# A change to a kernel

A Trainium2 kernel in raw Bass. Each change is traced through the code before it is run; then its result is given, and at the end why.

## The inputs

From the reference program:

~~~python
kernel_name = 'mk_seq_postln_d1_jaxref_r4_80aa3b'
~~~

The reference program's inputs, by name, type and shape:

~~~text
L0_attn_x: float32 [8, 512, 256]
L0_attn_ln1_w: float32 [256]
L0_attn_ln1_b: float32 [256]
L0_attn_Wqk: float32 [64, 256]
L0_attn_bqk: float32 [64]
L0_attn_Wv: float32 [512, 256]
L0_attn_bv: float32 [512]
L0_attn_Wg: float32 [512, 256]
L0_attn_bg: float32 [512]
L0_attn_Wo: float32 [256, 512]
L0_attn_bo: float32 [256]
L0_attn_ln2_w: float32 [256]
L0_attn_ln2_b: float32 [256]
L0_attn_gamma: float32 [4, 64]
L0_attn_beta: float32 [4, 64]
L0_attn_pos_emb: float32 [65]
L0_ffn_Wfc_s: float32 [256, 1024]
L0_ffn_bfc_s: float32 [1024]
L0_ffn_Wproj_s: float32 [1024, 256]
L0_ffn_bproj_s: float32 [256]
L0_ffn_Wr: float32 [256, 8]
L0_ffn_Wfc: float32 [8, 256, 1024]
L0_ffn_bfc: float32 [8, 1024]
L0_ffn_Wproj: float32 [8, 1024, 256]
L0_ffn_bproj: float32 [8, 256]
~~~

## The kernel

This version passes the check below. Parts that the changes do not touch are left out, as marked.

~~~python
from contextlib import ExitStack
import numpy as np
import concourse.bass as bass
from concourse import mybir
F32 = mybir.dt.float32
F32R = mybir.dt.float32r
BF16 = mybir.dt.bfloat16
I32 = mybir.dt.int32
U32 = mybir.dt.uint32
ALU = mybir.AluOpType
ACT = mybir.ActivationFunctionType
AX = mybir.AxisListType.X
P = 128
B, T, D = 8, 512, 256
N = B * T
QK = 64
E = 512
G = 64
MAX_REL = 32
HID = 1024
NE = 8
KD = D // P
KE = E // P
KH = HID // P
TT = T // P
NT = N // P
S = 512
ST = S // P
HS = S // 2
HT = HS // P
SHARED = N // S
FIRST = SHARED - 4
UNITS = (2 * N - NE) // HS + NE
BIG = (UNITS - NE) // 2
SMALL = UNITS - 2 * BIG
assert SMALL >= NE
ROUTED = BIG + SMALL
assert ROUTED % 2 == 0
SLOTS = UNITS * HS
COLS = SLOTS // P
# ... lines 41 to 45 left out
BQK, GQ, GK, BQ, BK, L1W, L1B, BG = 0, 2, 4, 6, 8, 10, 12, 14
NVEC = 18
def is_int(n):
    return isinstance(n, int)
def size(r, small):
    return HT if (r >= BIG if is_int(r) else small) else ST
def tiles(r, small):
# ... lines 53 to 58 left out
class Links:
    def __init__(self, engine, sem):
        self.engine, self.sem, self.base, self.k, self.loop = engine, sem, 0, 0, None
# ... lines 62 to 65 left out
    def total(self):
        return self.base + self.k
# ... lines 68 to 94 left out
def build(nc, a, out):
    ctx = ExitStack()
    def sem(name):
        return ctx.enter_context(nc.semaphore(name))
# ... lines 99 to 101 left out
    with ctx:
        keep = lambda n, s, t: ctx.enter_context(nc.sbuf_tensor("k_" + n, s, t))
# ... lines 104 to 113 left out
        xTh, xTl = [keep(f"xT{p}", [P, KD, T], F32R) for p in "hl"]
        uh = keep("uh", [P, KE, T], F32R)
        ld_xT = [sem(f"parts_loaded{i}") for i in range(2)]
        fc_mm, h_ev, hh_rd, hl_rd, pj_mm = (sem(n) for n in ("fc_product", "h_ready", "hh_ready", "hl_ready", "proj_product"))
        bank = [ctx.enter_context(nc.psum_tensor(f"bank{i}", [P, 512], F32)) for i in range(8)]
        attention(nc, a, locals())
        experts(nc, a, out, locals())
def attention(nc, a, shared):
    ident, ones2, logits = (shared[k] for k in ("ident", "ones2", "logits"))
    wstage, wfc1, wpj1, bpj_raw, bpj = (shared[k] for k in ("wstage", "wfc1", "wpj1", "bpj_raw", "bpj"))
    xTh, xTl, uh, ld_xT = (shared[k] for k in ("xTh", "xTl", "uh", "ld_xT"))
    fc_mm, h_ev, hh_rd, hl_rd, pj_mm, bank = (shared[k] for k in ("fc_mm", "h_ev", "hh_rd", "hl_rd", "pj_mm", "bank"))
    bfc, SHW = shared["bfc"], shared["SHW"]
    XHL, X1D, RES = (shared[k] for k in ("XHL", "X1D", "RES"))
    with ExitStack() as ctx:
        sb = lambda n, s, t=F32: ctx.enter_context(nc.sbuf_tensor("s_" + n, s, t))
        sem = lambda n: ctx.enter_context(nc.semaphore(n))
        pair = lambda n, s: [sb(n + p, s, F32R) for p in "hl"]
        vec = sb("vec", [P, NVEC])
# ... lines 133 to 143 left out
        x_in = sb("x_in", [P, TT, D])
        x_res = sb("x_res", [P, TT, D])
        xn = sb("xn", [P, TT, D])
        xT = sb("xT", [P, KD, T])
# ... lines 148 to 162 left out
        st = sb("st", [P, 2 * TT, 6])
        mean = sb("mean", [P, 2 * TT])
        var, rs, tmp = sb("var", [P, 2 * TT]), sb("rs", [P, 2 * TT]), sb("tmp", [P, 2 * TT])
        half = sb("half", [P, 2 * TT], I32)
# ... lines 167 to 170 left out
        raw_o = raw[:, 2560:3584].rearrange("p (k n) -> p k n", k=KE)
        e_h = [xT[:, k, :] for k in range(KD)]
        e_hh, e_hl = ([w[i][:, k, :] for i in range(2) for k in range(KD)] for w in (wg, wv))
        raw_bv, raw_bo = raw[0:BR, 3584:3584 + E], shared["bpj_raw"][1 - SHW]
# ... lines 175 to 180 stand in the diff
        dve_own, scale_rd = sem("vector_own"), sem("scales_ready")
        xn_ready, xT_mm, xT_ev, xTh_rd, xTl_rd = (sem(n) for n in ("xn_ready", "xT_transposed", "xT_evacuated", "xTh_ready", "xTl_ready"))
        v_mm, v_ev, q_mm, q_ev, qkr_rd, heads_rd = (sem(n) for n in ("v_product", "v_ready", "qk_product", "qk_ready", "qk_roped", "heads_ready"))
        o_mm, o_ev, g_mm, g_ev = (sem(n) for n in ("o_product", "o_evacuated", "gate_product", "gate_ready"))
# ... lines 185 to 193 left out
        x_view = a["x"].rearrange("(b t p) d -> b p t d", b=B, p=P)
# ... lines 195 to 197 left out
        def stages(b):
            is_main, ahead = (not is_int(b) or b < B), (not is_int(b) or b < B - 1)
            return is_main, ahead, not is_int(b) or 1 <= b <= B, not is_int(b) or 2 <= b <= B + 1
        def steps(engine, step, last_in_loop=B - 1, end=B + 2):
# ... lines 202 to 205 left out
            for b in range(last_in_loop, end):
                step(b)
        def bidx(ap, b):
            return ap[bass.ds(b, 1)].rearrange("b p t d -> (b p) t d")
# ... lines 210 to 216 stand in the diff
            load(ld_v0, (vec[:, :], a["vec"]), (ident[:, :], a["ident"]))
            load(ld_w[0], (raw_qk, a["wqk"]))
            load(ld_w[1], (raw_v, a["wv"]))
            load(ld_c0, (raw_bv, a["rows"][:, 0, :]), (raw_bo[:, :], a["rows"][:, 1, 0:D]), (ones_raw[:, :], a["ones"]))
# ... lines 221 to 226 stand in the diff
                 (bfc[SHW][:, :], a["bfc"][NE]), (bpj_raw[SHW][:, :], a["bproj"][NE]))
            skew = a["ext"][G - 1:G - 1 + (2 * G - 2) * G].rearrange("(j n) -> j n", n=2 * G - 2)[:, 0:G]
            for h in range(2):
                sp.dma_start(bias[h * G:(h + 1) * G, :], skew).then_inc(ld_c, 16)
            def first_parts(n):
                done, dst = (((g_mm, 4 * B), (xTh[:, :, :], xTl[:, :, :])), ((o_mm, 2 * B), (uh[:, 0:KD, :], uh[:, KD:, :])))[n]
                sp.wait_ge(*done)
# ... lines 234 to 236 left out
            def step(b):
                main, ahead, o, last = stages(b)
                if is_int(b) and b >= B:
                    first_parts(b - B)
                if o:
                    need(sp, res_used, b - 1)
                    sp.dma_start(x_res[:, :, :], bidx(x_view, b - 1)).then_inc(ld_r, 16)
                c = b - 2
                if last:
                    sp.wait_ge(x1_rd, c + 1)
                    sp.dma_start(bidx(x1_view, c), x1[:, :, :]).then_inc(x1_st, 16)
                    sp.dma_start(bidx(res_view, c), x1[:, :, :]).then_inc(x1_st, 16)
                if ahead:
                    sp.wait_ge(xn_ready, b + 2)
                    if not is_int(b) or b + 2 < B:
                        sp.dma_start(x_in[:, :, :], bidx(x_view, b + 2)).then_inc(ld_x, 16)
# ... lines 253 to 261 left out
                if is_int(b) and b == 0:
                    sp.wait_ge(ld_c, 16 * CONSTS)
                    sp.dma_start(RES[N:, :].rearrange("(p r) d -> p r d", p=P),
                                 ln2[:, 0:1, :].to_broadcast([P, ST, D])).then_inc(filled, 16)
# ... lines 266 to 273 left out
        def _(pool):
# ... lines 275 to 279 left out
            for c in range(2):
# ... lines 281 to 284 left out
                nc.gpsimd.tensor_tensor(w[1][:, :, :], src, w[0][:, :, :].bitcast(F32), ALU.subtract).then_inc(split_s, 1)
            pool.wait_ge(split_s, 4)
        @block.scalar
        def _(act):
            copy = lambda o, i: nc.scalar.activation(o, i, ACT.Copy)
# ... lines 290 to 305 stand in the diff
            def expert_chunk(j):
                act.wait_ge(fc_mm, j + 1)
                need(act, hl_rd, j - 1)
                nc.scalar.activation(e_h[j % 2], bank[j % 2][:, :], ACT.Gelu_apprx_tanh, bias=bfc[SHW][:, j:j + 1]).then_inc(h_ev, 1)
                act.wait_ge(h_ev, j + 1)
                need(act, pj_mm, j - 3)
                copy(e_hh[j % 4], e_h[j % 2]).then_inc(hh_rd, 1)
            def beside(*chunks):
                for j in chunks:
                    expert_chunk(j)
            def step(b):
                main, ahead, o, last = stages(b)
                at = lambda n: is_int(b) and b == n
                def keys():
# ... lines 320 to 322 left out
                    copy(kT[:, :, :].rearrange("p t (o n) -> p t o n", o=2),
                         bank[4][:, :].rearrange("p (t o n) -> p t o n", t=TT, o=2)[:, :, 1:2, :].to_broadcast([P, TT, 2, QK])).then_inc(kT_ev, 1)
                if main:
                    act.wait_ge(q_mm, b + 1)
                    for s in range(2):
                        need(act, qkr_rd, 2 * (b - 1) + s + 1)
                        src = slice(s * QK, (s + 1) * QK)
                        for dst in (slice(0, QK), slice(QK, P)):
                            nc.scalar.activation(qk[dst, s, :], bank[5][src, :], ACT.Silu,
                                                 bias=vec[src, BQK + s:BQK + s + 1]).then_inc(q_ev, 1)
                    for t in range(TT):
                        act.wait_ge(v_mm, 4 * b + t + 1)
                        nc.scalar.activation(v[:, t, :], bank[t][:, :], ACT.Silu).then_inc(v_ev, 1)
                if not is_int(b) or b >= 3:
                    act.wait_ge(lg_mm, b - 2)
                    copy(logits[:, bass.ds((b - 3) * TT, TT), :], bank[7][:, :].rearrange("p (t n) -> p t n", t=TT)[:, :, 0:NE]).then_inc(lg_ev, 1)
# ... lines 339 to 342 left out
                if main:
                    if ahead:
                        act.wait_ge(scale_rd, b + 2)
                        act.wait_ge(xT_mm, 2 * b + 2)
                        normed(xn, x_in, 0, xn_ready)
                    if is_int(b) and b == 0:
                        for m in range(KE):
                            act.wait_ge(g_mm, 4 * b + m + 1)
                            nc.scalar.activation(u[:, m, :], bank[m][:, :], ACT.Silu,
                                                 bias=vec[:, BG + m:BG + m + 1]).then_inc(g_ev, 1)
                        keys()
                    else:
                        keys()
                        for m in range(KE):
                            act.wait_ge(g_mm, 4 * b + m + 1)
                            nc.scalar.activation(u[:, m, :], bank[m][:, :], ACT.Silu,
                                                 bias=vec[:, BG + m:BG + m + 1]).then_inc(g_ev, 1)
                    act.wait_ge(kv_mm, b + 1)
                    nc.scalar.activation(kvh[:, :], bank[6][:, :], ACT.Copy, scale=1.0 / T).then_inc(kv_ev, 1)
# ... lines 362 to 368 left out
                if last:
                    for k in range(KD):
                        act.wait_ge(x1T_mm, 2 * c + k + 1)
                        need(act, x1l_rd, 2 * (c - 1) + k + 1)
                        copy(x1T[:, k, :], bank[4 + k][:, :]).then_inc(x1T_ev, 1)
# ... lines 374 to 384 left out
                    beside(7)
                if last:
                    act.wait_ge(lt_mm, c + 1)
                    copy(lgT[0:NE, :], bank[7][0:NE, :]).then_inc(lt_ev, 1)
                if at(B):
# ... lines 390 to 398 stand in the diff
        @block.vector
        def _(dve):
            link = Links(dve, dve_own)
            tt = nc.vector.tensor_tensor
            stt = nc.vector.scalar_tensor_tensor
            def norm(o, i, k):
                return nc.vector.tensor_scalar(o, i, mean[:, k:k + 1], rs[:, k:k + 1], ALU.subtract, ALU.mult)
            def rstd(lo, hi):
                moments(nc, link, st[:, lo:hi, :], mean[:, lo:hi], var[:, lo:hi], tmp[:, lo:hi])
                rsqrt(nc, link, rs[:, lo:hi], half[:, lo:hi], var[:, lo:hi], tmp[:, lo:hi])
            def stats(tiles, k, wait=None):
                for t, ap in enumerate(tiles):
                    if wait:
                        wait(t)
                    last = nc.vector.bn_stats(st[:, k + t, :], ap)
                link(last)
            def shifts(lo, hi):
                stt(shift[:, lo:hi], mean[:, lo:hi], -1.0, rs[:, lo:hi], ALU.mult, ALU.mult).then_inc(scale_rd, 1)
            def xT_rest(b):
                for c in range(KD):
                    dve.wait_ge(xTh_rd, 2 * b + c + 1)
                    tt(xTl[:, c, :], xT[:, c, :], xTh[:, c, :].bitcast(F32), ALU.subtract).then_inc(xTl_rd, 1)
            def bias_rows(dst, src):
                link(nc.vector.tensor_copy(dst, src))
                tt(dst[LO:BR], src[LO:BR], dst[LO:BR].bitcast(F32), ALU.subtract).then_inc(tab_rd, 1)
            def beside(*chunks):
                for j in chunks:
                    dve.wait_ge(hh_rd, j + 1)
                    tt(e_hl[j % 4], e_h[j % 2], e_hh[j % 4].bitcast(F32), ALU.subtract).then_inc(hl_rd, 1)
            def step(b):
                main, ahead, o, last = stages(b)
                at = lambda n: is_int(b) and b == n
                c = b - 2
                if last:
# ... lines 433 to 439 stand in the diff
                    now = slice(0 if ahead else TT, 2 * TT if last else TT)
                    moments(nc, link, st[:, now, :], mean[:, now], var[:, now], tmp[:, now])
                    if at(B + 1):
                        beside(4)
                    rsqrt(nc, link, rs[:, now], half[:, now], var[:, now], tmp[:, now])
# ... lines 445 to 447 left out
                def x1_rest():
                    for k in range(KD):
                        dve.wait_ge(x1h_rd, 2 * c + k + 1)
                        tt(x1l[:, k, :], x1T[:, k, :], x1h[:, k, :].bitcast(F32), ALU.subtract).then_inc(x1l_rd, 1)
                if main:
# ... lines 453 to 460 left out
                    stt(heads[:, 1, :], qkr[:, 1, :], vec[:, GK + 1:GK + 2], heads[:, 1, :], ALU.mult, ALU.add).then_inc(heads_rd, 1)
                    stt(heads[:, 0, :], qkr[:, 1, :], vec[:, GQ + 1:GQ + 2], heads[:, 0, :], ALU.mult, ALU.add).then_inc(heads_rd, 1)
                if o:
# ... lines 464 to 466 left out
                    stats(yo, TT, lambda t: t % 2 or dve.wait_ge(o_mm, 2 * (b - 1) + t // 2 + 1))
# ... lines 468 to 477 left out
                    for t in range(TT):
                        stt(z[:, t, :], yo[t], mean[:, TT + t:TT + t + 1], ln2[:, 0, :], ALU.subtract, ALU.mult).then_inc(o_ev, 1)
# ... lines 480 to 488 left out
                if main:
                    dve.wait_ge(lqh_rd, b + 1)
                    tt(qkr[QK:P, 1, :], heads[QK:P, 0, :], lq[QK:P, :].bitcast(F32), ALU.subtract).then_inc(lql_rd, 1)
# ... lines 492 to 505 left out
                    stt(kvl[:, :], bank[6][:, :], 1.0 / T, kvh[:, :].bitcast(F32), ALU.mult, ALU.subtract).then_inc(kvl_rd, 1)
                if ahead:
                    xT_rest(b + 1)
                def rest(m):
                    dve.wait_ge(uh_rd, 4 * b + m + 1)
                    tt(ul[:, m, :], u[:, m, :], uh[:, m, :].bitcast(F32), ALU.subtract).then_inc(ul_rd, 1)
                if main:
                    for m in range(KE):
                        dve.wait_ge(u_mm, 4 * b + m + 1)
                        tt(u[:, m, :], u[:, m, :], bank[1 + m][:, :], ALU.mult).then_inc(u_ml, 1)
                        if m:
                            rest(m - 1)
                        elif last:
                            x1_rest()
                    rest(KE - 1)
                elif at(B + 1):
# ... lines 522 to 536 stand in the diff
            dve.wait_ge(zeroed, 4)
            bias_rows(bv2[0:BR, :], raw_bv)
            weights_lo(2)
            dve.wait_ge(ld_v0, 32)
            dve.wait_ge(ld_c1, 16)
            for k, c in enumerate((BQ, BK)):
                link(nc.vector.tensor_scalar(offs[:, k, :], rope[:, 0, :], vec[:, c:c + 1], None, ALU.mult))
                link(stt(offs[:, k, :], rope[:, 1, :], vec[:, c + 1:c + 2], offs[:, k, :], ALU.mult, ALU.add))
# ... lines 545 to 550 left out
            tt(wrl[:, :, :], wr[:, :, :], wrh[:, :, :].bitcast(F32), ALU.subtract).then_inc(tab_rd, 1)
# ... lines 552 to 561 left out
        def _(pe):
            mm, tr = nc.tensor.matmul, nc.tensor.transpose
# ... lines 564 to 567 left out
            def transposes(src, banks, done):
                for c in range(KD):
                    for t in range(TT):
                        last = tr(bank[banks[c]][:, t * P:(t + 1) * P], src[:, t, c * P:(c + 1) * P], ident[:, :])
                    last.then_inc(done, 1)
# ... lines 573 to 583 left out
            def proj(j):
                pe.wait_ge(hl_rd, j + 1)
                for t in range(TT):
                    out = bank[2 + t // 2][:, t % 2 * D:t % 2 * D + D]
                    cols = slice(t * P, (t + 1) * P)
                    if j == 0:
                        mm(out, ones2[:, :], bpj[SHW][:, :], start=t % 2 == 0, stop=False, skip_group_check=True)
                    for p, (hs, w) in enumerate(((e_hh, 1), (e_hl, 0), (e_hh, 0))):
                        last_i = mm(out, hs[j % 4][:, cols], wpj1[w][:, j, :], start=False, stop=j == KH - 1 and p == 2,
                                    skip_group_check=True)
# ... lines 594 to 599 left out
            def step(b):
                main, ahead, o, last = stages(b)
# ... lines 602 to 605 left out
                if main:
                    if at(0):
                        pe.wait_ge(wl_rd, 1)
                    pe.wait_ge(xTh_rd, 2 * b + 2)
                    pe.wait_ge(xTl_rd, 2 * b + 2)
# ... lines 611 to 617 left out
                    for t in range(TT):
                        if t:
                            need(pe, u_ml, 4 * (b - 1) + t)
                        cols = slice(t * P, (t + 1) * P)
# ... lines 622 to 631 left out
                if o:
# ... lines 633 to 636 left out
                    for t in range(TT):
                        if t == 2:
                            need(pe, lg_ev, c)
                        cols = slice(t * P, (t + 1) * P)
# ... lines 641 to 646 left out
                def keys_and_scores():
# ... lines 648 to 653 left out
                    for t in range(TT):
                        cols = slice(t * P, (t + 1) * P)
# ... lines 656 to 675 left out
                if ahead:
                    pe.wait_ge(xn_ready, b + 2)
# ... lines 678 to 691 left out
                if main:
                    pe.wait_ge(kvl_rd, b + 1)
                    pe.wait_ge(lq_rd, 16 * b + 16)
                    for m in range(KE):
                        if m < 3:
                            pe.wait_ge(g_ev, 4 * b + m + 2)
                        elif last:
                            pe.wait_ge(x1T_ev, 2 * c + 1)
                        rows = slice(m * P, (m + 1) * P)
                        out = bank[1 + m]
                        mm(out[:, :], kvh[:, rows], lq[:, :], start=True, stop=False)
                        mm(out[:, :], kvl[:, rows], lq[:, :], start=False, stop=False)
                        for t in range(TT):
                            cols = slice(t * P, (t + 1) * P)
                            last_i = mm(out[:, cols], v[:, t, rows], att[:, t, :], start=False, stop=t == TT - 1)
# ... lines 707 to 709 left out
                if at(B + 1):
                    beside(7)
                    proj(KH - 2)
                if last:
                    if at(2):
# ... lines 715 to 721 stand in the diff
                        pe.wait_ge(lg_ev, c)
                    for k in range(KD):
                        last_i = three(bank[7][0:NE, :], wrh[:, k, :], wrl[:, k, :], x1h[:, k, :], x1l[:, k, :], k == 0, k == KD - 1)
                    last_i.then_inc(lt_mm, 1)
                if at(B):
# ... lines 727 to 732 stand in the diff
def experts(nc, a, out, shared):
    ident, ones2, logits = (shared[k] for k in ("ident", "ones2", "logits"))
    wstage, wfc1, wpj1, bfc, bpj_raw, bpj = (shared[k] for k in ("wstage", "wfc1", "wpj1", "bfc", "bpj_raw", "bpj"))
    xTh, xTl, uh, ld_xT = (shared[k] for k in ("xTh", "xTl", "uh", "ld_xT"))
    fc_mm, h_ev, hh_rd, hl_rd, pj_mm, bank = (shared[k] for k in ("fc_mm", "h_ev", "hh_rd", "hl_rd", "pj_mm", "bank"))
    XHL, X1D, RES = (shared[k] for k in ("XHL", "X1D", "RES"))
    with ExitStack() as ctx:
        sb = lambda n, s, t=F32: ctx.enter_context(nc.sbuf_tensor("s_" + n, s, t))
        sem = lambda n: ctx.enter_context(nc.semaphore(n))
        SHW = shared["SHW"]
        wfc = [[sb(f"wfc0{p}", [P, KD, HID], F32R) for p in "hl"]]
        wpj = [[sb(f"wpj0{p}", [P, KH, D], F32R) for p in "hl"]]
        wfc.insert(SHW, wfc1)
        wpj.insert(SHW, wpj1)
        acc = sb("acc", [P, NT, D])
        assert NT - FIRST * ST == NT // 2 and FIRST * TT * D <= 2 * NT * COLS
        pick = acc[:, FIRST * ST:, :].rearrange("p t d -> p (t d)").bitcast(BF16).rearrange("p (i n) -> p i n", n=P)
# ... lines 750 to 754 left out
        RING = 4
        h = [sb(f"h{i}", [P, S]) for i in range(2)]
        hh = [sb(f"hh{i}", [P, S], F32R) for i in range(RING)]
        hl = [sb(f"hl{i}", [P, S], F32R) for i in range(RING)]
# ... lines 759 to 772 left out
        both = sb("both", [P, NE * NT], BF16)
# ... lines 774 to 783 left out
        st = sb("mst", [P, 2 * TT, 6])
        m_now, r_now, var, tmp = (sb(n, [P, 2 * TT]) for n in ("m_now", "r_now", "mvar", "mtmp"))
        half = sb("mhalf", [P, 2 * TT], I32)
        mean, rs = sb("mmean", [P, NT]), sb("mrs", [P, NT])
        fcb, yb = [bank[i] for i in (0, 1, 4, 5)], [bank[2:4], bank[6:8]]
# ... lines 789 to 791 left out
        ld_b, ld_xb, ld_y = [sem(f"expert_biases_loaded{i}") for i in range(2)], sem("slots_loaded"), [sem(f"results_loaded{i}") for i in range(B)]
# ... lines 793 to 798 left out
        acc_rd = sem("acc_ready")
        e_rd, both_rd, cum_mm, own_rd = sem("exp_ready"), sem("choices_ready"), sem("counts_product"), sem("owners_ready")
        d_rd = sem("logits_shifted")
        hot_rd, map_mm, map_rd = sem("one_hots_ready"), sem("slot_map_product"), sem("slot_map_ready")
# ... lines 803 to 809 stand in the diff
        out_view = out.rearrange("(b t p) d -> b p t d", b=B, p=P)
        PLAIN = [("fc", j) for j in range(KH)]
        FIRST_T = PLAIN[0:6] + [("T", 0), ("T", 1)] + PLAIN[6:8]
        LATE = range(FIRST + ROUTED, SHARED + ROUTED)
        WITH_T = PLAIN[0:4] + [("T", 0)] + PLAIN[4:6] + [("T", 1)] + PLAIN[6:8]
        def side(r):
            return (r + FIRST) % 2
        def uses(r, i):
            return (r - side(i)) * 16
        def buffer(n, i, r):
            return i if r is not None else side(ROUTED) if late(n) else SHW
        def late(n):
            return is_int(n) and n in LATE
        def act_splits(r, small):
            return BIG < r <= ROUTED if is_int(r) else small
# ... lines 825 to 834 stand in the diff
                blocks_fn(n, n % 2, PLAIN, 0)
            blocks_fn(FIRST - 1, (FIRST - 1) % 2, FIRST_T, 0, r_next=0)
            blocks_fn(FIRST, side(0), WITH_T, 2, r=0, r_next=1)
            blocks_fn(FIRST + 1, side(1), WITH_T, 0, r=1, r_next=2)
            for first, rounds, small in ((2, (BIG - 3) // 2, False), (BIG + 1, (SMALL - 3) // 2, True)):
                with engine.Fori(0, rounds) as m:
                    for i in range(2):
                        r = m * 2 + first + i
                        blocks_fn(r + FIRST, side(i), WITH_T, 2 * (1 - i), r=r, r_next=r + 1, small=small)
                for r in (first + 2 * rounds, first + 2 * rounds + 1):
                    blocks_fn(r + FIRST, side(r), WITH_T if r < ROUTED - 1 else PLAIN, 2 * (1 - r % 2), r=r, r_next=r + 1)
            for n in LATE:
                blocks_fn(n, n % 2, PLAIN, 0)
        @block.sync
        def _(sp):
# ... lines 850 to 855 left out
            for n in range(2, FIRST):
                sp.wait_ge(fc_mm, (n - 1) * KH)
# ... lines 858 to 862 left out
            def expert(r, i, small=False):
# ... lines 864 to 868 left out
                sp.wait_ge(h_ev, (r + FIRST - 1) * KH)
# ... lines 870 to 875 left out
            for first, rounds, small in ((2, (BIG - 3) // 2, False), (BIG + 1, (SMALL - 3) // 2, True)):
                with sp.Fori(0, rounds) as m:
                    for i in range(2):
                        expert(m * 2 + first + i, side(i), small)
                for r in (first + 2 * rounds, first + 2 * rounds + 1):
                    expert(r, side(r))
            for c in range(2):
                sp.wait_ge(w_rd[c], ROUTED * 4)
                sp.dma_start(wstage[:, c, :], a["wall"][NE][:, c, :]).then_inc(ld_w[c], 16)
            sp.wait_ge(h_ev, LATE[0] * KH - KH)
            w = side(ROUTED)
            sp.dma_start(bfc[w][:, :], a["bfc"][NE]).then_inc(ld_b[w], 16)
            sp.dma_start(bpj_raw[w][:, :], a["bproj"][NE]).then_inc(ld_b[w], 16)
            for n in LATE:
                if n == LATE[2]:
                    sp.wait_ge(y_out, 16 * UNITS * HT)
                    for b in range(B):
# ... lines 893 to 901 stand in the diff
                need(pool, ld_xb, tiles(r, False) * 16)
                need(pool, t_mm, (r - 1) * 2)
                need(pool, meta_rd, r - 1)
                for t in range(size(r, False)):
                    at = tiles(r, False) + t
                    pool.indirect_dma_start(xb[i][:, t, :], None, X1D, bass.IndirectOffsetOnAxis(token[:, at:at + 1].bitcast(U32), 0),
                                            bounds_check=N - 1).then_inc(ld_xb, 16)
            def scatter(r, i):
                need(pool, y_out, tiles(r, False) * 16)
                for t in range(size(r, False)):
                    at = tiles(r, False) + t
# ... lines 913 to 926 left out
        def _(act):
# ... lines 928 to 932 left out
            def weights_hi(r, i, piece):
# ... lines 934 to 936 left out
                act.wait_ge((fc_mm, pj_mm)[c], (r + FIRST - 1) * KH)
                w = (wfc, wpj)[c][i][0][:].rearrange("p k n -> p (k n)")
                nc.scalar.activation(w[:, q * n:(q + 1) * n], wstage[:, c, q * n:(q + 1) * n], ACT.Copy).then_inc(whi_rd[c], 1)
            def shared_result(n, i):
                act.wait_ge(pj_mm, (n + 1) * KH)
                for t in range(ST):
                    nc.scalar.activation(acc[:, n * ST + t, :], yb[i][t // 2][:, t % 2 * D:t % 2 * D + D], ACT.Copy).then_inc(acc_rd, 1)
# ... lines 944 to 947 left out
            def slot_map_out():
                act.wait_ge(map_mm, 1)
                nc.scalar.activation(slot_map[:, :], bank[6][:, 0:2 * COLS], ACT.Copy).then_inc(map_ev, 1)
            dispatch = {**{(2, g + 1): lambda g=g: row_numbers(g) for g in range(KH - 1)}, (3, 0): lambda: row_numbers(KH - 1),
                        (3, 1): slot_map_out}
            def tokens(n, i, plan, bank0, r=None, r_next=None, small=False):
                w = buffer(n, i, r)
                for k, (kind, j) in enumerate(plan):
                    b = fcb[(bank0 + k) % 4]
                    cols = slice(0, P * (ST if r is None else size(r, small)))
                    if kind == "T":
                        act.wait_ge(t_mm, r_next * 2 + j + 1)
                        cols = slice(0, size(r_next, small) * P)
                        nc.scalar.activation(xh[1 - i][:, j, cols], b[:, cols], ACT.Copy).then_inc(xh_rd, 1)
                        continue
                    if j == 0 and (r is not None or late(n)):
                        act.wait_ge(ld_b[w], uses(ROUTED if late(n) else r, w) + 32)
                    act.wait_ge(fc_mm, n * KH + j + 1)
# ... lines 966 to 968 left out
                    act.wait_ge(h_ev, n * KH + j + 1)
                    need(act, pj_mm, n * KH + j + 1 - RING)
                    nc.scalar.activation(hh[j % RING][:, cols], h[j % 2][:, cols], ACT.Copy).then_inc(hh_rd, 1)
# ... lines 972 to 981 left out
            def normed(b):
                act.wait_ge(st_rd, [b in rows_ for kind, rows_ in PIECES if kind == "rstd"].index(True) + 1)
                for t in range(TT):
                    at = b * TT + t
                    nc.scalar.activation(acc[:, at, :], total_of[b][:, t * D:(t + 1) * D],
                                         ACT.Identity, scale=rs[:, at:at + 1], bias=mean[:, at:at + 1]).then_inc(o_rd, 1)
                act.wait_ge(o_rd, b * TT + TT)
                act.dma_start(out_view[b], acc[:, b * TT:(b + 1) * TT, :]).then_inc(o_out, 16)
# ... lines 990 to 996 left out
        def _(dve):
# ... lines 998 to 1002 left out
            def shifted_logits():
                link(red(cnt[:, 0, :], logits[:, :, :], AX, ALU.max))
                tt(rt[0][:, :, :], logits[:, :, :].rearrange("p t e -> p e t"), per_expert(cnt[:, 0, :]), ALU.subtract).then_inc(d_rd, 1)
# ... lines 1006 to 1018 left out
            def gates():
# ... lines 1020 to 1023 left out
                for k in range(2):
                    last = tt(gates2[:, :, k], cnt[:, 2 + k, :], cnt[:, 7, :], ALU.mult)
                last.then_inc(gates_rd, 1)
# ... lines 1027 to 1034 left out
            def starts():
# ... lines 1036 to 1038 left out
                total = rt[2][:, :, NT - 1]
# ... lines 1040 to 1063 left out
            def slots():
                for k in range(2):
                    link(tt(rt[k][:, :, :], choice[k][:, :, :], rt[2][:, :, :], ALU.mult))
                for k in range(2):
                    last = red(slot[:, k, :], over_experts(rt[k][:, :, :]), AX, ALU.add)
# ... lines 1069 to 1099 left out
            def split_piece(r, i, piece, small):
                c, q = piece // 4, piece % 4
                n = KD * HID // 4
                if q == 0:
                    dve.wait_ge(ld_w[c], r * 16 + 16)
                    dve.wait_ge((fc_mm, pj_mm)[c], (r + FIRST - 1) * KH)
# ... lines 1106 to 1111 left out
                tt(w[1], src, w[0].bitcast(F32), ALU.subtract).then_inc(w_rd[c], 1)
            def slots_meta(r, i, small):
                nt = size(r, small)
                if not late(r + FIRST):
                    dve.wait_ge(ld_xb, (tiles(r, small) + nt) * 16)
# ... lines 1117 to 1126 left out
                tt(bpj[i][LO:BR, :], bpj_raw[i][LO:BR, :], bpj[i][LO:BR, :].bitcast(F32), ALU.subtract).then_inc(bpj_rd, 1)
# ... lines 1128 to 1133 left out
            def y_results(r, i, small=False):
                dve.wait_ge(pj_mm, (r + FIRST + 1) * KH)
                dve.wait_ge(gb_rd, tiles(r, small) + size(r, small))
# ... lines 1137 to 1140 left out
            def shared_result(n, i):
                dve.wait_ge(pj_mm, (n + 1) * KH)
                dve.wait_ge(ld_y[n - ROUTED], 16)
                for t in range(ST):
                    tok = acc[:, (n - ROUTED) * ST + t, :]
                    shared_y = yb[i][t // 2][:, t % 2 * D:t % 2 * D + D]
                    tt(tok, shared_y, tok, ALU.add).then_inc(acc_rd, 1)
            def total(piece, batch_rows):
                for b in batch_rows:
                    if piece == "sum":
                        dve.wait_ge(ld_y[b], 16)
                        tt(total_of[b], total_of[b], acc[:, b * TT:(b + 1) * TT, :].rearrange("p t d -> p (t d)"),
                           ALU.add).then_inc(tot_rd, 1)
                    if piece == "statistics":
                        if b < FIRST:
                            dve.wait_ge(tot_rd, b + 1)
                        else:
                            dve.wait_ge(acc_rd, b * TT + TT)
                        for t in range(TT):
                            last = nc.vector.bn_stats(st[:, b % 2 * TT + t, :], total_of[b][:, t * D:(t + 1) * D])
                if piece == "statistics":
                    link(last)
                if piece == "rstd":
                    b, n = batch_rows[0], len(batch_rows) * TT
                    at, now = slice(b % 2 * TT, b % 2 * TT + n), slice(b * TT, b * TT + n)
                    moments(nc, link, st[:, at, :], m_now[:, at], var[:, at], tmp[:, at])
                    rsqrt(nc, link, r_now[:, at], half[:, at], var[:, at], tmp[:, at])
                    nc.vector.tensor_copy(rs[:, now], r_now[:, at])
                    stt(mean[:, now], m_now[:, at], -1.0, r_now[:, at], ALU.mult, ALU.mult).then_inc(st_rd, 1)
            def tokens(n, i, plan, bank0, r=None, r_next=None, small=False):
                for k, (kind, j) in enumerate(plan):
                    cols = slice(0, P * (ST if r is None else size(r, small)))
                    if kind == "T":
                        cols = slice(0, size(r_next, small) * P)
                        dve.wait_ge(xh_rd, r_next * 2 + j + 1)
                        tt(xl[1 - i][:, j, cols], fcb[(bank0 + k) % 4][:, cols], xh[1 - i][:, j, cols].bitcast(F32), ALU.subtract).then_inc(xl_rd, 1)
                        continue
                    dve.wait_ge(hh_rd, n * KH + j + 1)
                    tt(hl[j % RING][:, cols], h[j % 2][:, cols], hh[j % RING][:, cols].bitcast(F32), ALU.subtract).then_inc(hl_rd, 1)
# ... lines 1180 to 1189 left out
                    if is_int(n) and (n, j) in SUMS:
                        total(*SUMS[n, j])
# ... lines 1192 to 1195 left out
            def counted(n, *args, small=False, **kw):
                if is_int(n):
# ... lines 1198 to 1200 left out
                else:
                    link.enter(n, FIRST + (BIG + 1 if small else 2), SMALL_LINKS if small else BLOCK_LINKS)
                    tokens(n, *args, small=small, **kw)
                    link.leave()
            loops = [BIG - 3, SMALL - 3]
            shifted_logits()
# ... lines 1207 to 1215 stand in the diff
                   ALU.mult, ALU.add).then_inc(last_rd, 1)
        @block.tensor
        def _(pe):
            mm = nc.tensor.matmul
            def project(n, i, j, r, small):
                w = buffer(n, i, r)
                pe.wait_ge(hl_rd, n * KH + j + 1)
                if j == 0:
                    if r is not None or late(n):
                        if late(n):
                            pe.wait_ge(bpj_rd, 1)
                        pe.wait_ge(w_rd[1], ((ROUTED if late(n) else r) + 1) * 4)
                    if late(n) and n < LATE[0] + 2:
                        pe.wait_ge(y_ev, tiles(n - FIRST - 1, False))
                    elif late(n):
                        pe.wait_ge(acc_rd, (n - 1 - ROUTED) * ST)
                    elif r is None or (is_int(r) and r < 2):
                        need(pe, acc_rd, (n - 1) * ST)
                    else:
                        pe.wait_ge(y_ev, tiles(r - 1, small))
                    if is_int(n) and n == 2:
                        pe.wait_ge(cum_rd, 1)
                    if is_int(n) and n == 3:
                        pe.wait_ge(map_ev, 1)
                for t in range(ST if r is None else size(r, small)):
                    o = yb[i][t // 2][:, t % 2 * D:t % 2 * D + D]
                    cols = slice(t * P, (t + 1) * P)
                    if j == 0 and r is None:
                        mm(o, ones2[:, :], bpj[w][:, :], start=t % 2 == 0, stop=False, skip_group_check=True)
                    hs = (hh[j % RING], hl[j % RING], hh[j % RING])
                    for p, ws in enumerate((1, 0, 0)):
                        last = mm(o, hs[p][:, cols], wpj[w][ws][:, j, :], start=r is not None and j == 0 and p == 0 and t % 2 == 0,
                                  stop=j == KH - 1 and p == 2, skip_group_check=True)
                last.then_inc(pj_mm, 1)
            map_after = {(3, 0): (KH - 2,), (3, 1): (KH - 1,), **{(2, j): (j - 2,) for j in range(2, KH)}}
            def tokens(n, i, plan, bank0, r=None, r_next=None, small=False):
                w = buffer(n, i, r)
                before = PLAIN if r is None else FIRST_T if is_int(r) and r == 0 else WITH_T
                for k, (kind, j) in enumerate(plan):
                    if k >= 4:
                        okind, oj = plan[k - 4]
                        if okind == "fc":
                            pe.wait_ge(h_ev, n * KH + oj + 1)
                        else:
                            pe.wait_ge(xl_rd, r_next * 2 + oj + 1)
                    else:
                        okind, oj = before[k - 4]
                        if okind == "fc":
                            pe.wait_ge(h_ev, (n - 1) * KH + oj + 1)
# ... lines 1265 to 1267 left out
                    if kind == "T":
                        if j == 0:
                            pe.wait_ge(ld_xb, (tiles(r_next, small) + size(r_next, small)) * 16)
                        for t in range(size(r_next, small)):
                            last = nc.tensor.transpose(b[:, t * P:(t + 1) * P], xb[1 - i][:, t, j * P:(j + 1) * P], ident[:, :])
                        last.then_inc(t_mm, 1)
                        continue
                    if j == 0:
                        if r is None:
                            pe.wait_ge(ld_xT[i], ((n - ROUTED if late(n) else n) - i) * 16 + 32)
                        if late(n):
                            pe.wait_ge(w_rd[0], (ROUTED + 1) * 4)
# ... lines 1280 to 1283 left out
                    cols = slice(0, P * (ST if r is None else size(r, small)))
                    for c in range(KD):
                        for p, (ws, xs) in enumerate(((0, xl), (1, xh), (0, xh))):
                            last = mm(b[:, cols], wfc[w][ws][:, c, rows_], xs[i][:, c, cols], start=c == 0 and p == 0,
                                      stop=c == KD - 1 and p == 2)
                    last.then_inc(fc_mm, 1)
                    if is_int(n) and n == 1 and j == 5:
# ... lines 1291 to 1293 left out
                        pe.wait_ge(acc_rd, ST)
                        mm(c[:, 0:NE * NT], trib[:, 0, :], both[:, :], start=True, stop=True)
                        mm(c[:, NE * NT:], trib[:, 1, :], both[:, :], start=True, stop=True).then_inc(cum_mm, 1)
                    if j >= 2:
                        project(n, i, j - 2, r, small)
                    if is_int(n) and (n, j) in map_after:
                        if j == 2:
                            pe.wait_ge(acc_rd, 2 * ST)
                        for g in map_after[n, j]:
                            pe.wait_ge(hot_rd, g + 1)
                            pe.wait_ge(row_rd, g + 1)
                            for m in range(g * HOT, (g + 1) * HOT):
                                last = mm(bank[6][:, 0:2 * COLS], pick[:, m, :], codes[:, m, :], start=m == 0, stop=m == 2 * NT - 1)
                        if g == KH - 1:
                            last.then_inc(map_mm, 1)
                    if j < 2 and not (is_int(n) and n == 1):
                        if is_int(n) and n == LATE[0]:
                            project(n - 1, 1 - i, KH - 2 + j, ROUTED - 1, small)
                        elif r is None:
                            project(n - 1, 1 - i, KH - 2 + j, None, small)
# ... lines 1314 to 1321 stand in the diff
BEFORE = FULL + MOST
BLOCK = BEFORE + NE * NE
TOK = BLOCK + BIG
IOTA = TOK + NT
# ... lines 1326 to 1329 left out
def constants():
# ... lines 1331 to 1343 left out
    half = QK // 2
# ... lines 1345 to 1350 left out
def layout(i):
    f = {k: np.asarray(v) for k, v in i.items()}
    A, F = "L0_attn_", "L0_ffn_"
    halves = lambda x: np.concatenate([x[..., QK // 2:], x[..., :QK // 2]], -1)
    twice = lambda x, y: np.stack([np.concatenate([x, y]), np.concatenate([halves(x), halves(y)])], 1)
    chunks = lambda x: x.reshape(-1, P, x.shape[-1]).transpose(1, 0, 2)
    g, be, bqk = f[A + "gamma"], f[A + "beta"], f[A + "bqk"]
    vec = np.concatenate([twice(bqk, bqk), twice(g[0], g[1]), twice(g[2], g[3]), twice(be[0], be[1]), twice(be[2], be[3]),
# ... lines 1359 to 1372 left out
    return {"x": f[A + "x"].reshape(N, D), "vec": vec, "wqk": wqk, "wv": chunks(f[A + "Wv"].T), "wg": chunks(f[A + "Wg"].T),
            "wo": chunks(f[A + "Wo"].T), "rows": rows, "ext": np.tile(ext, G),
# ... lines 1375 to 1386 left out
~~~

## The check

Each version is built for the chip and then run in the instruction-level simulator with its race detector on. The run must end, and the outputs must be finite and agree with the reference within bounds. A version can fail by a data race, a semaphore race, a deadlock, NaN or inf, wrong values, a read of memory that it has not written, or a refusal by the build. The simulator fills memory that was never written with NaN and refuses most reads of bytes that still belong to an earlier tile. The race detector takes semaphore waits and drains, with what follows from them, as order. Queue order serves between TensorE's matmuls and transposes, except in the row-tile case below; on another engine it does not order a compute instruction's write after an earlier compute instruction's read, whatever the distance. It also counts as data races, when nothing orders them, two engines on one PSUM bank and 32-partition quadrant, reads included; two matmuls from different row tiles of one tiling mode into one bank and quadrant; and two Pool instructions in which different Q7 cores both read or both write the same 16 partitions, the cores being counted from each operand's start partition. A wait on an engine's compute instruction covers its earlier compute instructions. Most reads of SBUF or PSUM bytes last written under another tensor's name are refused, padding included.

## Change 1, to the kernel above

~~~diff
--- before.py
+++ after.py
@@ -175,6 +175,7 @@
         ld_v0, ld_c0, ld_c1, ld_c = sem("norm_consts_loaded"), sem("bias_rows_loaded"), sem("rope_loaded"), sem("consts_loaded")
         ld_w = [sem(f"{n}_loaded") for n in ("wqk", "wv", "wg", "wo")]
         ld_x, ld_r = sem("x_loaded"), sem("residual_loaded")
+        ld_x0, xn_rest, first_xT = [sem(f"first_x_loaded{h}") for h in range(2)], sem("first_xn_rest_ready"), sem("first_xT_evacuated")
         ld_s = sem("shared_weights_loaded")
         filled = sem("spare_rows_filled")
         wh_rd, wl_rd, split_s = sem("weights_hi_ready"), sem("weights_lo_ready"), sem("shared_weights_split")
@@ -210,7 +211,9 @@
         weights, raws = (wqk, wv, wg, wo), (raw_qk, raw_v, raw_g, raw_o)
         @block.sync
         def _(sp):
-            sp.dma_start(x_in[:, :, :], bidx(x_view, 0)).then_inc(ld_x, 16)
+            for h in range(2):
+                half = slice(h * TT // 2, (h + 1) * TT // 2)
+                sp.dma_start(x_in[:, half, :], bidx(x_view, 0)[:, half, :]).then_inc(ld_x0[h], 16)
             def load(done, *pairs):
                 for dst, src in pairs:
                     sp.dma_start(dst, src).then_inc(done, 16)
@@ -221,6 +224,7 @@
             load(ld_c1, (rope[:, :, :], a["rope"]))
             load(ld_w[2], (raw_g, a["wg"]))
             sp.wait_ge(xn_ready, 1)
+            sp.wait_ge(xn_rest, TT // 2)
             sp.dma_start(x_in[:, :, :], bidx(x_view, 1)).then_inc(ld_x, 16)
             load(ld_w[3], (raw_o, a["wo"]))
             load(ld_c, (ln2[:, :, :], a["ln2"]), (wr[:, :, :], a["wr"]),
@@ -290,16 +294,16 @@
             def weights_hi(n):
                 act.wait_ge(ld_w[n], 16)
                 copy(weights[n][0][:], raws[n]).then_inc(wh_rd, 1)
-            def x_transposed(b):
-                for c in range(KD):
+            def x_transposed(b, chunks=range(KD)):
+                for c in chunks:
                     act.wait_ge(xT_mm, 2 * b + c + 1)
                     nc.scalar.activation(xT[:, c, :], bank[(7, 0)[c]][:, :], ACT.Identity, scale=vec[:, L1W + c:L1W + c + 1],
                                          bias=vec[:, L1B + c:L1B + c + 1]).then_inc(xT_ev, 1)
-                for c in range(KD):
-                    act.wait_ge(xT_ev, 2 * b + c + 1)
+                for c in chunks:
+                    act.wait_ge(xT_ev, 1 if is_int(b) and b == 0 else 2 * b + c)
                     copy(xTh[:, c, :], xT[:, c, :]).then_inc(xTh_rd, 1)
-            def normed(o, i, k, done):
-                for t in range(TT):
+            def normed(o, i, k, done, tiles=range(TT)):
+                for t in tiles:
                     last = nc.scalar.activation(o[:, t, :], i[:, t, :], ACT.Identity, scale=rs[:, k + t:k + t + 1],
                                                 bias=shift[:, k + t:k + t + 1])
                 last.then_inc(done, 1)
@@ -390,9 +394,9 @@
                     beside(4, 5)
             weights_hi(0)
             act.wait_ge(scale_rd, 1)
-            normed(xn, x_in, 0, xn_ready)
+            normed(xn, x_in, 0, xn_ready, range(TT // 2))
             act.wait_ge(ld_v0, 32)
-            x_transposed(0)
+            x_transposed(0, (0,))
             for n in (1, 2, 3):
                 weights_hi(n)
             steps(act, step, end=B + 3)
@@ -433,7 +437,7 @@
                     dve.wait_ge(res_used, c + 1)
                     stats([z[:, t, :] for t in range(TT)], TT)
                 if ahead:
-                    dve.wait_ge(ld_x, 16 * (b + 2))
+                    dve.wait_ge(ld_x, 16 * (b + 1))
                     stats([x_in[:, t, :] for t in range(TT)], 0)
                 if ahead or last:
                     need(dve, xn_ready, min(b, B - 1) + 1 if is_int(b) else b + 1)
@@ -522,15 +526,25 @@
                     beside(6)
                     x1_rest()
                     beside(7)
-            dve.wait_ge(ld_x, 16)
-            stats([x_in[:, t, :] for t in range(TT)], 0)
+            stats([x_in[:, t, :] for t in range(TT)], 0, lambda t: t % 2 or dve.wait_ge(ld_x0[t // 2], 16))
             rstd(0, TT)
             shifts(0, TT)
+            for t in range(TT // 2, TT):
+                norm(xn[:, t, :], x_in[:, t, :], t).then_inc(xn_rest, 1)
             def weights_lo(n):
                 dve.wait_ge(wh_rd, n + 1)
                 tt(weights[n][1][:], raws[n], weights[n][0][:].bitcast(F32), ALU.subtract).then_inc(wl_rd, 1)
             weights_lo(0)
-            xT_rest(0)
+            dve.wait_ge(ld_v0, 32)
+            dve.wait_ge(xT_mm, 2)
+            nc.vector.tensor_scalar(xT[:, 1, :], bank[0][:, :], vec[:, L1W + 1:L1W + 2], vec[:, L1B + 1:L1B + 2],
+                                    ALU.mult, ALU.add).then_inc(first_xT, 1)
+            dve.wait_ge(first_xT, 1)
+            dve.wait_ge(xTh_rd, 1)
+            nc.vector.tensor_copy(xTh[:, 1, :], xT[:, 1, :]).then_inc(xTh_rd, 1)
+            dve.wait_ge(xTh_rd, 2)
+            for c in range(KD):
+                tt(xTl[:, c, :], xT[:, c, :], xTh[:, c, :].bitcast(F32), ALU.subtract).then_inc(xTl_rd, 1)
             weights_lo(1)
             dve.wait_ge(ld_c0, 48)
             nc.vector.tensor_copy(ones2[:, :], ones_raw[:, :])
@@ -715,7 +729,7 @@
                         pe.wait_ge(tab_rd, 5)
                     pe.wait_ge(x1l_rd, 2 * c + 2)
                     if ahead:
-                        pe.wait_ge(xT_ev, 2 * (b + 1) + 1)
+                        pe.wait_ge(xT_ev, 2 * (b + 1))
                     if at(B):
                         pe.wait_ge(o_ev, 4 * B)
                     if at(B + 1):
@@ -727,6 +741,7 @@
                     beside(4, 5)
             pe.wait_ge(ld_v0, 32)
             pe.wait_ge(xn_ready, 1)
+            pe.wait_ge(xn_rest, TT // 2)
             transposes(xn, (7, 0), xT_mm)
             steps(pe, step, end=B + 3)
 STEP_LINKS, BLOCK_LINKS, SMALL_LINKS = 33, 10, 6
@@ -803,7 +818,7 @@
         row_rd, map_ev = sem("row_numbers_ready"), sem("slot_map_evacuated")
         dve_own = sem("vector_own2")
         tot_rd, o_rd, o_out = sem("totals_ready"), sem("out_ready"), sem("out_stored")
-        last_rd = sem("last_row_ready")
+        last_rd, last_mm = sem("last_row_ready"), sem("last_products")
         block = ctx.enter_context(nc.Block())
         gate_view = X1D[:, D:].rearrange("(t p) w -> p t w", p=P)
         res_view = RES[0:N, :].rearrange("(b t p) d -> b p t d", b=B, p=P)
@@ -825,10 +840,10 @@
         PIECES = [("sum", (0, 1)), ("statistics", (0, 1)), ("rstd", (0, 1)), ("sum", (2, 3)), ("statistics", (2, 3)), ("rstd", (2, 3)),
                   ("statistics", (4,)), ("statistics", (5,)), ("rstd", (4, 5)), ("statistics", (6,)), ("rstd", (6,)),
                   ("statistics", (7,)), ("rstd", (7,))]
-        AFTER = [(1, 0), (1, 2), (1, 3), (1, 5), (1, 6), (1, 7), (2, 2), (3, 2), (3, 3), (3, 4), (3, 5)]
+        AFTER = [(1, 0), (1, 2), (1, 3), (1, 5), (1, 6), (1, 7), (2, 2), (2, 3), (2, 4), (3, 2), (3, 3)]
         SUMS = {(LATE[0] + n, j): piece for (n, j), piece in zip(AFTER, PIECES)}
-        NORMS = {(LATE[0] + n, j): b for b, (n, j) in enumerate([(1, 5), (1, 6), (2, 1), (2, 3), (3, 5), (3, 6), (3, 7)])}
-        assert len(LATE) == 4 and FIRST == 4
+        NORMS = {(LATE[0] + n, j): b for b, (n, j) in enumerate([(1, 5), (1, 7), (2, 1), (2, 3), (2, 5), (2, 7), (3, 4)])}
+        assert len(LATE) == 4 and FIRST == 4 and len(SUMS) == len(PIECES) - 2
         HOT = 2 * NT // KH
         def order(blocks_fn, engine):
             for n in range(1, FIRST - 1):
@@ -893,9 +908,11 @@
                         sp.dma_start(total_of[b].rearrange("p (t d) -> p t d", t=TT), res_view[b]).then_inc(ld_y[b], 16)
                 sp.wait_ge(fc_mm, (n - 1) * KH)
                 parts(n - ROUTED, n % 2)
-            sp.wait_ge(last_rd, TT)
-            sp.dma_start(out_view[B - 1], acc[:, (B - 1) * TT:, :]).then_inc(o_out, 16)
-            sp.wait_ge(o_out, 16 * B)
+            for h in range(2):
+                half = slice(h * TT // 2, (h + 1) * TT // 2)
+                sp.wait_ge(last_rd, half.stop)
+                sp.dma_start(out_view[B - 1][:, half, :], acc[:, (B - 1) * TT:, :][:, half, :]).then_inc(o_out, 16)
+            sp.wait_ge(o_out, 16 * (B + 1))
         @block.gpsimd
         def _(pool):
             def gather(r, i):
@@ -1207,9 +1224,19 @@
             probabilities()
             dve.wait_ge(ld_c, 16)
             order(counted, dve)
-            shared_result(LATE[-1], LATE[-1] % 2)
-            for piece in PIECES[len(SUMS):]:
-                total(*piece)
+            dve.wait_ge(ld_y[B - 1], 16)
+            at = (B - 1) * TT
+            def statistics_of(t):
+                dve.wait_ge(acc_rd, at + t + 1)
+                return nc.vector.bn_stats(st[:, (B - 1) % 2 * TT + t, :], acc[:, at + t, :])
+            for t in range(ST):
+                dve.wait_ge(last_mm, t + 1)
+                shared_y = yb[LATE[-1] % 2][t // 2][:, t % 2 * D:t % 2 * D + D]
+                tt(acc[:, at + t, :], shared_y, acc[:, at + t, :], ALU.add).then_inc(acc_rd, 1)
+                if t:
+                    statistics_of(t - 1)
+            link(statistics_of(ST - 1))
+            total(*PIECES[-1])
             dve.wait_ge(st_rd, [kind for kind, rows_ in PIECES].count("rstd"))
             for t in range((B - 1) * TT, B * TT):
                 ts(acc[:, t, :], acc[:, t, :], rs[:, t:t + 1], mean[:, t:t + 1],
@@ -1314,8 +1341,17 @@
                         else:
                             project(n - 1, 1 - i, KH - 2 + j, None if is_int(r) and r == 0 else r - 1, small)
             order(tokens, pe)
-            for j in (KH - 2, KH - 1):
-                project(LATE[-1], LATE[-1] % 2, j, None, False)
+            n, i, w = LATE[-1], LATE[-1] % 2, side(ROUTED)
+            pe.wait_ge(hl_rd, n * KH + KH - 1)
+            for j, t in ((6, 0), (6, 1), (7, 0), (6, 2), (7, 1), (6, 3), (7, 2), (7, 3)):
+                if (j, t) == (KH - 1, 0):
+                    pe.wait_ge(hl_rd, n * KH + KH)
+                cols = slice(t * P, (t + 1) * P)
+                for hs, ws, last_of in ((hh, 1, False), (hl, 0, False), (hh, 0, j == KH - 1)):
+                    last = mm(yb[i][t // 2][:, t % 2 * D:t % 2 * D + D], hs[j % RING][:, cols], wpj[w][ws][:, j, :], start=False,
+                              stop=last_of, skip_group_check=True)
+                if j == KH - 1:
+                    last.then_inc(last_mm, 1)
 KEY = 0
 MOST = N // HS
 FULL = KEY + NE
~~~

### Trace

1. The diff in order.
- Semaphores `ld_x0[0..1]`, `xn_rest`, `first_xT` are added.
- SP loads x batch 0 in two halves on `ld_x0`; the batch 1 load also waits `xn_rest`.
- ACT `x_transposed` takes chunks and has a new `xT_ev` wait; `normed` takes tiles. At the start ACT does tiles 0-1 and chunk 0 only.
- DVE's `ld_x` target drops by 16. DVE normalizes tiles 2-3 and evacuates bank 0 into `xT[:,1]`, `xTh[:,1]`.
- PE's `xT_ev` target drops by 1, and PE waits `xn_rest`.
- Experts: `last_mm` is added; `AFTER` and `NORMS` are retimed.
- The SP final store goes in halves, with `o_out` to 16*(B+1).
- The DVE tail works per tile on `last_mm`; the PE tail interleaves j=6,7 over t, writing `yb[LATE[-1] % 2]`.

2. x load. `half` is 0:2, then 2:4. `stats` calls `t % 2 or dve.wait_ge(ld_x0[t // 2], 16)`, so t=0 waits half 0 and t=2 waits half 1; t=1 and t=3 follow those. `ld_x` now starts at batch 1: step 0 waits 16 (batch 1), step 3 waits 64 (batch 4), step 6 waits 112 (batch 7). SP issues seven loads in all. The counts agree.

3. First normalization. ACT writes `xn` tiles 0 and 1 after `scale_rd` 1, which follows DVE's waits on both halves; `xn_ready` becomes 1. DVE's `norm` writes tiles 2 and 3, and `xn_rest` becomes 2 = TT//2. `rs` is ready for DVE, since `shifts` reads it just before in the same way, after `rstd` and its links. PE waits both semaphores before `transposes`.
Can batch 1 overwrite `x_in` early? `sp.wait_ge(xn_rest, TT // 2)` covers DVE's reads, `bn_stats` included, and `xn_ready` 1 covers ACT's.
Does DVE later overwrite `mean` and `rs` without order after `norm` reads them? DVE's `dve.wait_ge(xT_mm, 2)` follows PE's wait on `xn_rest` 2, so those reads are finished.

4. First transpose. PE fills bank 7 and then bank 0, with `xT_mm` 1, 2. ACT takes bank 7, `xT_ev` 1, then waits 1 and writes `xTh[:,0]`, `xTh_rd` 1. DVE waits `ld_v0` 32 (vec) and `xT_mm` 2, and reads bank 0 with two SBUF pointer scalars of one dtype, which VectorE may do. It waits `first_xT`, then `xTh_rd` 1, writes `xTh[:,1]` (`xTh_rd` 2), waits 2, and subtracts twice (`xTl_rd` 2).
Can ACT's batch 1 increment of `xTh_rd` meet the wait for 2? ACT's next chunk waits `xT_mm` 3, and PE transposes batch 1 only after `pe.wait_ge(xTl_rd, 2 * b + 2)` at b=0. That also orders ACT's rewriting of `xT` after DVE's reads, and PE's next write of bank 0 after DVE's read.

5. `xT_ev` now runs one lower. For b=1 the chunks give 2 and 3, and the waits `2 * b + c` are 2 and 3; for b=7, 14 and 15. PE's `2 * (b + 1)` at b=2 is 6, the value after chunk 0 of batch 3, which frees bank 7 as before. Any wait on `xT_ev` in lines left out cannot be checked.

6. `AFTER` has 11 entries and `PIECES` has 13, so the assert holds. Batch 5 statistics move to (2,3), `rstd` of 4 and 5 to (2,4), batch 6 statistics to (3,2), `rstd` 6 to (3,3). They need DVE's `shared_result` of the preceding block to be already issued; its call site lies in lines left out. PE supplies `pj_mm` for that block after fc(n,1), so a call at j of 1 or 2 would work. This stays open.
ACT's `NORMS`: batch 0 at (1,5) needs `st_rd` 1 from (1,3); batch 2 at (2,1) needs 2 from (1,7); batch 4 at (2,5) needs 3 from (2,4); batch 6 at (3,4) needs 4 from (3,3). Each is produced from hh chunks that ACT already issued, so there is no cycle among these.

7. Store counts. ACT issues seven stores (112) and SP two (32), together 144 = 16*9. SP waits `last_rd` 2, then 4, matching the four per-tile increments. This closes.

8. PE tail operands. Here w is `side(ROUTED)`, which `buffer` gives for a late block. The triples (hh,1), (hl,0), (hh,0) match `project`. `hl_rd` n*8+7 precedes j=6, and n*8+8 precedes the first j=7. `pj_mm` stops two short, but ACT's largest printed need there is n*8+4. For each t, j=6 comes before j=7, so sums are complete at `last_mm` t+1.

9. Banks in the tail. `yb[i][t // 2][:, t % 2 * D:...]`, with D=256 fp32, puts t=0 and t=1 in the two halves of one 2 KiB bank, and t=2 and t=3 in the next. PE's order is (6,0), (6,1), (7,0) with `last_mm` 1, (6,2), (7,1) with `last_mm` 2, (6,3), (7,2) with 3, (7,3) with 4.
DVE passes `dve.wait_ge(last_mm, t + 1)` at t=0 on the increment of (7,0), then `tt(..., shared_y, ...)` reads columns 0-255 of the first bank on all 128 partitions. PE goes on to (6,2) in the other bank, then (7,1), writing columns 256-511 of the bank DVE reads.
Does any wait hold (7,1) until that read ends? After the `hl_rd` wait at (7,0), PE's printed tail contains no wait at all; DVE's `acc_rd` increment is not consulted there. Does the read have to wait for (7,1)? No, its threshold is 1.
The Trainium skill's PSUM page says a different address in the same bank and quadrant still collides, TensorE write against VectorE read included. The disjoint columns are therefore no defence. Interposing (6,2) gives distance, not order. The old tail waited for every product through `pj_mm`, which excluded this.

10. The second bank repeats it: (7,2) raises `last_mm` to 3, DVE may read t=2, and (7,3) immediately writes the other half of that bank.

11. Rest of the DVE tail: `statistics_of(t-1)` waits `acc_rd` 28+t, reached by its own adds (28 from earlier batches, then 29 to 32). It writes `st` 4 to 7, which `rstd` 7 reads after `link`. Batch 7's residual is waited through `ld_y[B - 1]`. The values are sound.

12. Weighing: the attention prologue closes on its waits. The `AFTER` timing depends on unseen lines and is only a possible hang. The unordered PE write and DVE read in one PSUM bank and quadrant follow from printed lines on every schedule. The forecast is a data race, first between (7,1) and the DVE add for t=0.

Verdict before the run: it fails with a data race (chance of passing: 4 in 100).

### Result

The version failed with a data race.

~~~text
PsumBankConflict: PSUM bank conflict (core 0): DVE READ(bank6) and the earlier PE WRITE(bank6) both use PSUM bank 6, partitions 0-31, and nothing orders them: the earlier instruction is PE instruction #5797 and engine DVE is only synchronized with PE instructions through #5791.
Prior Instruction I-9663 :  PE Matmult out=[dt.float32@bank6_set+256:[[512, 128], [1, 256]]] in=[dt.float32r@s_wpj0h_set+1792:[[2048, 128], [1, 256]], dt.float32r@s_hh3_set+128:[[512, 128], [1, 128]]] start_tensor_calc=False stop_tensor_calc=True tile_size=(128, 128) tile_position=(0, 0)  update:S[last_products]++1
Current Instruction I-6677 : DVE TensorTensor wait:S[last_products]>=1 out=[dt.float32@s_acc_set+7168:[[8192, 128], [1, 256]]] in=[dt.float32@bank6_set:[[512, 128], [1, 256]], dt.float32@s_acc_set+7168:[[8192, 128], [1, 256]]] op=AluOpType.add  update:S[acc_ready]++1
~~~

## Trying a fix

Steps 9 and 10. The message's PE write #5797, from `hh3` at column 128 into `bank6+256`, is the last product of (7,1); #5791 is (7,0)'s increment that DVE's threshold of 1 accepts. A repair can hold each read until its bank's last product: counts 2 and 4.

~~~diff
--- before.py
+++ after.py
@@ -1231,5 +1231,5 @@
                 return nc.vector.bn_stats(st[:, (B - 1) % 2 * TT + t, :], acc[:, at + t, :])
             for t in range(ST):
-                dve.wait_ge(last_mm, t + 1)
+                dve.wait_ge(last_mm, t // 2 * 2 + 2)
                 shared_y = yb[LATE[-1] % 2][t // 2][:, t % 2 * D:t % 2 * D + D]
                 tt(acc[:, at + t, :], shared_y, acc[:, at + t, :], ALU.add).then_inc(acc_rd, 1)
~~~

The DVE thresholds become 2, 2, 4, 4. `last_mm` 2 comes with (7,1), after which the PE tail writes only the second bank; 4 comes with (7,3), its last write. PE waits on nothing from this DVE loop, so no cycle arises. DVE had reached the tail's first add, which speaks against an earlier deadlock. The remaining risk is a fault in the later statistics or the two half stores, whose counts close. Chance of passing: 93 in 100.

The patched version passed the check.

The pass confirms thresholds 2, 2, 4, 4 and the half stores; the patched version was not run on a chip. The patch cures the fault: each add now follows its bank's last product. It gives up the overlap of the t=0 add with (6,2) and (7,1), and of the t=2 add with (7,3); per-tile statistics and interleaved products stay. A PE wait on `acc_rd` before (7,1) and (7,3) was another place, not run.

## Why change 1 failed

The deciding rule comes from the Trainium skill's PSUM page and the check text: two engines on one bank and 32-partition quadrant collide even at different columns. Before the change, one `pj_mm` wait for the whole block came before DVE's first read.

A chip would be harmed if the two overlap: the page measured `PSUM_COLLISION`, status 1004 and wrong data for a TensorE write against a VectorE read (this kernel not run there).

The trace in hindsight. The forecast was right, by the true cause, and step 9 decided it. Step 10's second conflict, (7,3) against the t=2 read, was not reported by the run; the patched version lacks it, because t=2 now waits for `last_mm` 4, raised by (7,3). Steps 5 and 6 left doubts on left-out lines: unseen `xT_ev` waits and the call site of `shared_result`. The patched version leaves `AFTER`, `NORMS` and the `xT_ev` waits alone and passes, so in the simulator those doubts are closed.

To carry over. When a matmul tail is made to signal per output tile, check which tiles share a PSUM bank and quadrant: the reader must wait for a signal that comes after the last write to that bank, or the next write must wait for the reader.
